# A change to a kernel

A Trainium2 kernel in raw Bass. Each change is traced through the code before it is run; then its result is given, and at the end why.

## The inputs

From the reference program:

~~~python
kernel_name = 'mk_flamingo_gated_d1_seqx_r4_7e32c1'
~~~

The reference program's inputs, by name, type and shape:

~~~text
x: float32 [8, 256, 512]
ctx_2048: float32 [8, 256, 512]
mask_BxSx4224_bf0: bool [8, 256, 1056]
g_xattn: float32 [1]
g_ffn: float32 [1]
L0_xattn_wq: float32 [512, 512]
L0_xattn_wk: float32 [512, 512]
L0_xattn_wv: float32 [512, 512]
L0_xattn_wo: float32 [512, 512]
L0_ffn_gate_w: float32 [64, 512]
L0_ffn_mask_up_w: float32 [8, 512, 8]
L0_ffn_gate_proj_w: float32 [8, 352, 512]
L0_ffn_up_proj_w: float32 [8, 352, 512]
L0_ffn_down_proj_w: float32 [8, 512, 352]
L0_ffn_inv_map: int32 [8, 8]
~~~

## The kernel

This version passes the check below. Parts that the changes do not touch are left out, as marked.

~~~python
from contextlib import ExitStack
import concourse.bass as bass
from concourse import mybir
ALU = mybir.AluOpType
ACT = mybir.ActivationFunctionType
AX = mybir.AxisListType
F32 = mybir.dt.float32
F32R = mybir.dt.float32r
I32 = mybir.dt.int32
P = 128
B, S, D = 8, 256, 512
DT = D // P
ST = S // P
NT = B * ST
N = B * S
KEYS = 2 * S
KT = KEYS // P
BANK = 512
E, G, GS, INNER = 64, 8, 8, 352
# ... lines 20 to 25 left out
QUADS = 2 * UNITS
# ... lines 27 to 32 left out
GROUP_A, GROUP_B, GROUP_C = slice(0, 3), slice(3, 6), slice(6, 8)
# ... lines 34 to 48 left out
def f32(ap):
    return ap.bitcast(F32)
# ... lines 51 to 55 left out
def accumulate(nc, out, pairs):
    for n, (stationary, moving) in enumerate(pairs):
        last = nc.tensor.matmul(out, stationary, moving, start=n == 0, stop=n == len(pairs) - 1)
# ... lines 59 to 61 left out
        self.engine, self.semaphore, self.per_turn = engine, semaphore, per_turn
    def begin(self, turn):
        self.before, self.n = turn * self.per_turn, 0
# ... lines 65 to 72 left out
        self.first = b == 0
        self.second = b == 1
        self.next = b is None or b + 1 < B
        self.back = b is None or b >= 1
        self.route = b is None or b >= 2
# ... lines 78 to 86 left out
def layer_program(nc, x, ctx_nat, ctx_t, w_qkvo, w_gate_up, w_down, mask_up, gate_t, inv_map, gains, out):
    with ExitStack() as stack:
# ... lines 89 to 151 left out
        sums_raw, sums_lo, sums_hi = [], [], []
# ... lines 153 to 168 left out
        kt_hi = a("kt_hi", [P, DT, KEYS], F32R)
        kt_lo = a("kt_lo", [P, DT, KEYS], F32R)
        at_context = a.at
        ctxt_raw = a("ctxt_raw", [P, DT, S], F32)
        ctx_raw = a("ctx_raw", [P, ST, D], F32)
        at_values = a.at
        v_hi = a("v_hi", [P, KT, D], F32R)
        v_lo = a("v_lo", [P, KT, D], F32R)
# ... lines 177 to 182 left out
        pt_lo = a("pt_lo", [P, KT, S], F32R)
        at_probs = a.at
        probs = a("probs", [P, ST, KEYS], F32)
        x2_raw = nc.alloc_sbuf_tensor_at("x2_raw", [P, DT, S], F32, offset=at_probs)
        at_ot = a.at
        ot_hi = a("ot_hi", [P, DT, S], F32R)
        ot_lo = a("ot_lo", [P, DT, S], F32R)
        w_raw = nc.alloc_sbuf_tensor_at("w_raw", [P, 2, DT, D], F32, offset=at_pt)
        x2r_hi = nc.alloc_sbuf_tensor_at("x2r_hi", [P, DT, S], F32R, offset=at_pt)
        x2r_lo = nc.alloc_sbuf_tensor_at("x2r_lo", [P, DT, S], F32R, offset=at_pt + width([P, DT, S]))
# ... lines 193 to 201 left out
        def piece_home(i):
            return i % 2 if i < PIECES else 2
# ... lines 204 to 248 left out
        bank = [stack.enter_context(nc.psum_tensor(f"bank{i}", [P, BANK], F32)) for i in range(8)]
# ... lines 250 to 272 left out
        s_kc_hi, s_kc_lo, s_vc_hi, s_vc_lo = map(sem, ("kc_hi", "kc_lo", "vc_hi", "vc_lo"))
# ... lines 274 to 276 left out
        s_x2, s_x2_hi, s_x2_lo, s_x2_raw = map(sem, ("x2_ready", "x2_hi_done", "x2_lo_done", "x2_raw_done"))
        s_x2_out, s_x2_raw_out, s_scal_out, s_soft_out = map(
# ... lines 279 to 288 left out
        s_piece_sum, s_piece_hi, s_piece_lo, s_piece_out = map(
            sem, ("piece_sums", "piece_hi", "piece_lo", "piece_stored"))
# ... lines 291 to 319 left out
        quads = [Quad(q) for q in range(QUADS)]
        block = stack.enter_context(nc.Block())
        @block.sync
        def _(sp):
# ... lines 324 to 332 left out
            sp.dma_start(ctxt_raw[:], ctx_t[0]).then_inc(s_ctxt_in, 16)
            sp.dma_start(ctx_raw[:], ctx_tiles[0]).then_inc(s_ctx_in, 16)
# ... lines 335 to 338 left out
            def store_x2(r, hi, lo):
                tokens = slice(r * S, (r + 1) * S)
                sp.wait_ge(s_x2_lo, 2 * r + 2)
                sp.dma_start(x2h_dram[:, :, tokens], f32(hi[:])).then_inc(s_x2_out, 16)
                sp.dma_start(x2l_dram[:, :, tokens], f32(lo[:])).then_inc(s_x2_out, 16)
                sp.wait_ge(s_x2_raw, r + 1)
                sp.dma_start(x2_dram[:, :, tokens], x2_raw[:]).then_inc(s_x2_raw_out, 16)
            def store_scalars(r):
                sp.wait_ge(s_scal, r + 1)
                sp.dma_start(scal_rows[r], scal_out[:].rearrange("p t j g -> p (t j g)"),
                             allow_slow_non_contiguous=True).then_inc(s_scal_out, 16)
            def store_soft(r):
                sp.wait_ge(s_st_sb, r + 1)
                sp.dma_start(soft_dram[:, :, r * S:(r + 1) * S], f32(soft_out[:])).then_inc(s_soft_out, 16)
# ... lines 353 to 359 left out
            def load_piece(i):
                first, second, _ = piece_tokens(i)
# ... lines 362 to 365 left out
                sp.wait_ge(s_x2_raw_out, 16 * (second // S + 1))
                for n, at in enumerate((first, second)):
                    sp.dma_start(sums_raw[piece_home(i)][:, n], x2_dram[:, :, at:at + PIECE]).then_inc(s_piece_in[piece_home(i)], 16)
            def store_piece(i):
                _, _, at = piece_tokens(i)
                sp.wait_ge(s_piece_lo, i + 1)
                for dram, part in ((th_dram, sums_hi), (tl_dram, sums_lo)):
                    sp.dma_start(dram[:, :, :, at:at + PIECE].rearrange("p t k n -> p (t k) n"),
                                 f32(part[piece_home(i)][:]).rearrange("p c k n -> p (c k) n")).then_inc(s_piece_out, 16)
            def load_block(s, order):
                which = ORDER[order]
                into = tokens_at(s, order)
                for part, (x2p_dram, tp_dram) in enumerate(((x2h_dram, th_dram), (x2l_dram, tl_dram))):
# ... lines 379 to 385 left out
            for b in range(B):
                if b == B - 1:
                    sp.wait_ge(s_piece_out, 32 * PIECES)
                    load_weights(quads[0])
# ... lines 390 to 392 left out
                if b >= 2:
                    store_x2(b - 2, ot_hi, ot_lo)
                if b >= 3:
                    store_scalars(b - 3)
                if b + 1 < B:
                    sp.wait_ge(s_kc_lo, b + 1)
                    sp.dma_start(ctxt_raw[:], ctx_t[b + 1]).then_inc(s_ctxt_in, 16)
# ... lines 400 to 405 left out
                if b + 1 < B:
                    sp.wait_ge(s_vc_lo, b + 1)
                    sp.dma_start(ctx_raw[:], ctx_tiles[b + 1]).then_inc(s_ctx_in, 16)
# ... lines 409 to 424 left out
            sp.wait_ge(s_kc_lo, B)
            sp.wait_ge(s_vc_lo, B)
            load_weights(quads[1])
# ... lines 428 to 432 left out
            load_weights(quads[2])
# ... lines 434 to 438 left out
            sp.wait_ge(s_scal_out, 16 * (B - 3))
            for j in range(2):
                load_scalars(0, j)
            for quad in quads:
                q, u, j = quad.q, quad.u, quad.j
                if 1 <= q < QUADS - 2:
                    sp.wait_ge(s_fw_lo, 3 * q + 3)
                    load_weights(quads[q + 2])
                if q + 1 < QUADS and not quads[q + 1].first_pass:
                    after = quads[q + 1]
                    sp.wait_ge(s_m3, q)
                    sp.dma_start(f32(a_stack[:, after.j]).rearrange("p m r -> p (m r)"),
                                 a_dram[2 * after.p + after.j]).then_inc(s_a_in[after.j], 16)
# ... lines 452 to 457 left out
                if q == 0:
                    store_x2(B - 2, x2r_hi, x2r_lo)
                if q == 2:
                    store_x2(B - 1, x2r_hi, x2r_lo)
# ... lines 462 to 472 left out
                if q == 21:
                    for order, read in enumerate((s_m1, s_m6)):
# ... lines 475 to 485 left out
                if q == 20:
                    sp.wait_ge(s_soft_out, 16 * B)
                    sp.wait_ge(s_scal_out, 16 * B)
# ... lines 489 to 491 left out
                if q == 21:
                    sp.wait_ge(s_m3, q)
                    load_soft(1, 0)
                    for order, read in enumerate((s_m2, s_p5, s_m7, s_m4)):
# ... lines 496 to 503 left out
                if q in (24, 25):
                    tiles = slice(4 * (q - 24), 4 * (q - 23))
                    sp.wait_ge(s_res, PAIRS * UNIT_TILES - UNIT_TILES + tiles.stop)
                    sp.dma_start(out_tiles[:, tiles, :], xres[:, tiles, :]).then_inc(s_out, 16)
            stores = [slice(UNIT_TILES, UNIT_TILES + 4)] + [slice(t, t + 1) for t in range(UNIT_TILES + 4, NT)]
# ... lines 509 to 513 left out
        def _(pool):
# ... lines 515 to 518 left out
                           base=0, channel_multiplier=0).then_inc(s_const, 1)
            pool.wait_ge(s_const, 1)
            nc.gpsimd.affine_select(out=ident[:], in_=ident[:], compare_op=ALU.not_equal, fill=1.0, base=0,
# ... lines 522 to 535 stand in the diff
            context_lo(1)
            pool.wait_ge(s_mu_hi, 3)
            nc.gpsimd.tensor_tensor(mu[:, :, :, A_REST], mu_raw[:], f32(mu[:, :, :, A_HI]), ALU.subtract).then_inc(s_mu_lo, 1)
            def weight_sums(quad):
                raw = raw_of(quad)
                pool.wait_ge(s_w_in[quad.q % 2], 16 * (quad.q // 2 + 1))
                nc.gpsimd.tensor_tensor(raw[:, W_S1], raw[:, W_U0], raw[:, W_U1], ALU.add).then_inc(s_sums, 1)
                nc.gpsimd.tensor_tensor(raw[:, W_S3], raw[:, W_G0], raw[:, W_U0], ALU.subtract).then_inc(s_sums, 1)
                pool.wait_ge(s_sums, 4 * quad.q + 1)
                nc.gpsimd.tensor_tensor(raw[:, W_S2], raw[:, W_S1], raw[:, W_G0], ALU.subtract).then_inc(s_sums, 1)
                pool.wait_ge(s_sums, 4 * quad.q + 3)
                nc.gpsimd.tensor_tensor(raw[:, W_S4], raw[:, W_G1], raw[:, W_S2], ALU.subtract).then_inc(s_sums, 1)
            def weight_low(quad, n, group):
                pool.wait_ge(s_fw_hi, 3 * quad.q + n + 1)
                nc.gpsimd.tensor_tensor(wgu_lo[:, group], raw_of(quad)[:, group], f32(wgu_hi[:, group]),
                                        ALU.subtract).then_inc(s_fw_lo, 1)
            def piece_sums(i):
                raw = sums_raw[piece_home(i)]
                chunk_0, chunk_1 = raw[:, 0], raw[:, 1]
                low, high = slice(0, 2), slice(2, 4)
                pool.wait_ge(s_piece_in[piece_home(i)], 32 * (i // 2 + 1 if i < PIECES else i - PIECES + 1))
                nc.gpsimd.tensor_tensor(chunk_0[:, low], chunk_1[:, low], chunk_0[:, low],
                                        ALU.subtract).then_inc(s_piece_sum, 1)
                pool.wait_ge(s_piece_sum, 4 * i + 1)
                nc.gpsimd.tensor_tensor(chunk_1[:, low], chunk_1[:, high], chunk_1[:, low],
                                        ALU.subtract).then_inc(s_piece_sum, 1)
                pool.wait_ge(s_piece_sum, 4 * i + 2)
                nc.gpsimd.tensor_tensor(chunk_1[:, high], chunk_1[:, high], chunk_0[:, low],
                                        ALU.subtract).then_inc(s_piece_sum, 1)
                pool.wait_ge(s_piece_sum, 4 * i + 3)
                nc.gpsimd.tensor_tensor(chunk_0[:, high], chunk_0[:, high], chunk_1[:, high],
# ... lines 567 to 584 stand in the diff
                pool.wait_ge(s_wd_hi, 2 * u + j + 1)
                hi, lo = wd_of(u)
                nc.gpsimd.tensor_tensor(lo[:, j], wd_raw[:, j], f32(hi[:, j]), ALU.subtract).then_inc(s_wd_lo, 1)
            def act_low(quad, c):
                hi, lo = at_block(quad.u, quad.j, c)
                pool.wait_ge(s_at_hi, 2 * quad.q + c + 1)
                nc.gpsimd.tensor_tensor(lo, tmp[quad.set][:, SUM_3 if c else ACTED], f32(hi),
                                        ALU.subtract).then_inc(s_at_lo, 1)
            weight_sums(quads[1])
            for quad in quads:
                q = quad.q
                if quad.j == 0 and quad.u >= 2:
                    for j in range(2):
                        wd_low(quad.u - 1, j)
# ... lines 599 to 607 stand in the diff
                    if q == 2:
# ... lines 609 to 616 stand in the diff
                    if q < 3:
                        weight_sums(quads[q + 2])
                    if q in (11, 13, 15, 17):
                        piece_sums(PIECES + (q - 11) // 2)
            for j in range(2):
                wd_low(UNITS - 1, j)
            act_low(quads[-1], 0)
            act_low(quads[-1], 1)
        @block.scalar
        def _(eng):
# ... lines 627 to 632 left out
            def weight_hi(m, j):
                eng.wait_ge(s_win[m][j], 16)
                nc.scalar.copy(half_of(w_hi(m), j), half_of(w_raw_of(m), j)).then_inc(s_w_hi, 1)
            def hi_of(ready, done, value, dst, src):
                eng.wait_ge(ready, value)
                nc.scalar.copy(dst, src).then_inc(done, 1)
            def norm_hi(b):
                for j in range(2):
                    hi_of(s_xnt, s_xnt_hi, 2 * b + j + 1, xnt_hi[:, 2 * j:2 * j + 2, :], bank[2 + j][:])
# ... lines 642 to 650 stand in the diff
            def token_exp(r):
                eng.wait_ge(s_centre, r + 1)
                nc.scalar.activation(prob[:], prob[:], ACT.Exp).then_inc(s_exp_tok, 1)
            def weights_copy(r, at=6):
                eng.wait_ge(s_wet, r + 1)
                nc.scalar.copy(we_t[:], bank[at][0:E, 0:S]).then_inc(s_wet_sb, 1)
# ... lines 657 to 659 left out
            def soft_copies(r):
                soft_half = soft.rearrange("p t (h e) -> p (t h) e", h=2)
                eng.wait_ge(s_soft, r + 1)
                nc.scalar.copy(stack_tok[:].rearrange("p t h (k e) -> p (t h) k e", e=HALF_E)[:, :, 0:3, :],
                               soft_half.unsqueeze(2).broadcast_to([P, 2 * ST, 3, HALF_E])).then_inc(s_soft_hi, 1)
            def soft_t_copy(r):
                eng.wait_ge(s_st, r + 1)
                nc.scalar.copy(soft_out[:], bank[7][:].rearrange("p (h n) -> p h n", h=2)).then_inc(s_st_sb, 1)
            def group_a(quad):
                return GROUP_A if quad.first_pass else GROUP_A_LATER
            def weight_high(quad, n, group):
                eng.wait_ge(s_sums, 4 * quad.q + 4)
                nc.scalar.copy(wgu_hi[:, group], raw_of(quad)[:, group]).then_inc(s_fw_hi, 1)
            def piece_high(i):
                eng.wait_ge(s_piece_sum, 4 * i + 4)
                nc.scalar.copy(sums_hi[piece_home(i)][:], sums_raw[piece_home(i)][:]).then_inc(s_piece_hi, 1)
            def iteration(b, part):
                r = b - 2
                for j in range(2):
                    hi_of(s_q, s_q_hi, 2 * b + j + 1, qt_hi[:, 2 * j:2 * j + 2, :], bank[j][:])
                if part.first:
                    for j in range(2):
# ... lines 682 to 697 stand in the diff
                    soft_exp(b - 3)
                    soft_copies(b - 3)
                if part.route:
                    logits_copy(r)
                if part.route:
                    out_hi(b - 1, stored=b - 1)
# ... lines 704 to 707 left out
                eng.wait_ge(s_ctx_in, 16 * (b + 1))
                nc.scalar.copy(v_hi[:, 0:ST, :], ctx_raw[:]).then_inc(s_vc_hi, 1)
                if part.route:
# ... lines 711 to 716 stand in the diff
                if part.route:
                    eng.wait_ge(s_x2_raw_out, 16 * (b - 1))
                for t in range(ST):
                    eng.wait_ge(s_bias, 2 * b + t + 1)
                    nc.scalar.activation(probs[:, t, :], bank[t][:], ACT.Exp, bias=exp_bias[:, t:t + 1],
                                         scale=SCALE, accum_out=row_sum[:, t:t + 1]).then_inc(s_exp, 1)
                    if part.first and t == 0:
# ... lines 724 to 733 stand in the diff
                    hi_of(s_pt, s_pt_hi, 2 * b + j + 1, pt_hi[:, 2 * j:2 * j + 2, :], bank[6 + j][:])
            for j in range(2):
# ... lines 736 to 741 left out
            nc.scalar.copy(gate_w[:, :, 0, :], gate_raw[:]).then_inc(s_gate_hi, 1)
            for b in range(B):
                iteration(b, Parts(b))
                if b == 1:
                    eng.wait_ge(s_mu, 16)
                    for copied in (A_HI, A_LO, A_HI_2):
                        nc.scalar.copy(mu[:, :, :, copied], mu_raw[:]).then_inc(s_mu_hi, 1)
            def act_high(quad, c):
                q, u, j = quad.q, quad.u, quad.j
                hi, _ = at_block(u, j, c)
# ... lines 752 to 757 left out
                else:
                    eng.wait_ge(s_x2_raw_out, 16 * B)
                nc.scalar.copy(hi, tmp[quad.set][:, SUM_3 if c else ACTED]).then_inc(s_at_hi, 1)
            def late_x2_hi(r, first):
                for j in range(2):
                    hi_of(s_x2, s_x2_hi, 2 * r + j + 1, x2r_hi[:, 2 * j:2 * j + 2, :], bank[first + j][:])
            def down_weights(u):
                hi, _ = wd_of(u)
                eng.wait_ge(s_wd_in, 16 * (u + 1))
                if 1 <= u < UNITS - 1:
# ... lines 768 to 774 stand in the diff
                nc.scalar.preload_act_table(ACT.Exp)
                if tokens is not None:
# ... lines 777 to 781 left out
            def first_sum(quad):
# ... lines 783 to 786 left out
                nc.scalar.copy(tmp[quad.set][:, SUM_1], bank[BANKS[quad.set][0]][:]).then_inc(s_s1, 1)
            for quad in quads:
                q, u, s = quad.q, quad.u, quad.s
                sums = tmp[quad.set]
                psum_a = bank[BANKS[quad.set][0]]
# ... lines 792 to 805 stand in the diff
                    exponentials(tokens=B - 2, groups=B - 3)
                if q == 5:
# ... lines 808 to 828 left out
                if q in (12, 14, 16, 18):
                    piece_high(PIECES + (q - 12) // 2)
                if after:
                    eng.wait_ge(s_m2, q + 1)
# ... lines 833 to 838 stand in the diff
                    down_weights(0)
                eng.wait_ge(s_c11, q + 1)
# ... lines 841 to 843 left out
                if after and q >= 1:
                    eng.wait_ge(s_m7, q + 1)
                    weight_high(after, 1, GROUP_B)
                if q == 0:
# ... lines 848 to 855 stand in the diff
                    eng.wait_ge(s_m3, q + 1)
                    weight_high(after, 2, GROUP_C)
# ... lines 858 to 863 left out
            act_high(quads[-1], 1)
        @block.vector
        def _(dve):
# ... lines 867 to 873 left out
            def rsqrt_of_variance(step, variance, y, width):
                v, z, bits = var_eps[:, 0:width], newton[:, 0:width], seed[:, 0:width]
                step(nc.vector.tensor_scalar(v, variance, EPS, None, ALU.add))
                step(nc.vector.tensor_scalar(bits, v.bitcast(I32), 1, None, ALU.logical_shift_right))
                step(nc.vector.tensor_scalar(bits, bits, -1.0, RSQRT_SEED, ALU.mult, ALU.add))
                step(nc.vector.tensor_copy(y, bits.bitcast(F32)))
                for _ in range(NEWTON):
                    step(nc.vector.tensor_tensor(z, y, y, ALU.mult))
                    step(nc.vector.scalar_tensor_tensor(out=z, in0=z, scalar=-0.5, in1=v, op0=ALU.mult, op1=ALU.mult))
                    step(nc.vector.scalar_tensor_tensor(out=y, in0=z, scalar=1.5, in1=y, op0=ALU.add, op1=ALU.mult))
            def norm_stats(t0, t1):
                for t in range(t0, t1):
                    if t < ST:
                        dve.wait_ge(s_x0[t], 16)
                    last = nc.vector.bn_stats(stats_x[:, t, :], xres[:, t, :])
                step(last)
                for t in range(t0, t1):
                    last = nc.vector.bn_aggr(mv[:, t, :], stats_x[:, t, :])
                step(last)
                rsqrt_of_variance(step, mv[:, t0:t1, 1], rstd[:, t0:t1], t1 - t0)
            def norm_apply(b):
                for t in range(ST):
                    n = ST * b + t
                    nc.vector.tensor_scalar(xn[:, t, :], xres[:, bass.ds(n, 1), :], mv[:, bass.ds(n, 1), 0],
                                            rstd[:, bass.ds(n, 1)], ALU.subtract, ALU.mult).then_inc(s_xn, 1)
            def lo_of(hi_done, done, value, dst, src, hi):
                dve.wait_ge(hi_done, value)
                nc.vector.tensor_tensor(dst, src, f32(hi), ALU.subtract).then_inc(done, 1)
            def norm_lo(b):
                for j in range(2):
                    at = slice(2 * j, 2 * j + 2)
                    lo_of(s_xnt_hi, s_xnt_lo, 2 * b + j + 1, xnt_lo[:, at, :], bank[2 + j][:], xnt_hi[:, at, :])
            def out_lo(b):
                for j in range(2):
                    at = slice(2 * j, 2 * j + 2)
                    lo_of(s_o_hi, s_o_lo, 2 * b + j + 1, ot_lo[:, at, :], bank[4 + j][:], ot_hi[:, at, :])
            def weight_lo(m, j):
                lo_of(s_w_hi, s_w_lo, 2 * m + j + 1, half_of(w_lo(m), j), half_of(w_raw_of(m), j), half_of(w_hi(m), j))
            def residual(b, t, first=4):
# ... lines 913 to 915 left out
                nc.vector.scalar_tensor_tensor(out=row, in0=bank[first + t][:], scalar=out_coef[:, t:t + 1], in1=row,
                                               op0=ALU.mult, op1=ALU.add).then_inc(s_x1, 1)
# ... lines 918 to 922 left out
            def norm2(r):
# ... lines 924 to 926 left out
                for t in range(ST):
                    last = nc.vector.bn_aggr(mv_2[:, t, :], stats_2[:, t, :])
                norm2_step(last)
                rsqrt_of_variance(norm2_step, mv_2[:, :, 1], rstd_2[:], ST)
                norm2_step.end()
                for t in range(ST):
                    n = ST * r + t
                    nc.vector.tensor_scalar(xn[:, t, :], xres[:, bass.ds(n, 1), :], mv_2[:, t, 0:1], rstd_2[:, t:t + 1],
                                            ALU.subtract, ALU.mult).then_inc(s_xn2, 1)
            def per_row(v, n):
                return v.unsqueeze(2).broadcast_to([P, v.shape[1], n])
            def route_centre(r, logits_bank):
# ... lines 939 to 944 left out
                nc.vector.tensor_tensor(prob[:], logits, per_row(tok_max[:], E), ALU.subtract).then_inc(s_centre, 1)
            def route_top(r):
# ... lines 947 to 949 left out
                route(nc.vector.tensor_reduce(tok_sum[:], prob[:], AX.X, ALU.add))
# ... lines 951 to 953 left out
                for t in range(ST):
                    last = nc.vector.max(top8[:, t, :], prob[:, t, :])
                route(last)
                apart()
                for t in range(ST):
                    last = nc.vector.match_replace(rest[:, t, :], top8[:, t, :], prob[:, t, :], 0.0)
                route(last)
                route.end()
                nc.vector.tensor_tensor(rest[:], prob[:], rest[:], ALU.subtract).then_inc(s_we, 1)
# ... lines 963 to 966 left out
            def route_groups(r):
                dve.wait_ge(s_flat_sb, r + 1)
                route = route_step[2]
                route.begin(r)
                route(nc.vector.tensor_scalar(soft, flat, 0.0, NEG_INF, ALU.is_equal, ALU.mult))
                route(nc.vector.tensor_tensor(soft, soft, flat, ALU.add))
                route(nc.vector.tensor_reduce(grp_max[:], soft_group, AX.X, ALU.max))
                nc.vector.tensor_tensor(soft_group, soft_group, per_row(grp_max[:], GS),
                                        ALU.subtract).then_inc(s_gcentre, 1)
            def route_scalars(r):
# ... lines 977 to 979 left out
                route(nc.vector.tensor_reduce(scal_flat, by_group, AX.X, ALU.add))
                nc.vector.tensor_scalar(scal_out[:].rearrange("p t h g -> p (t h g)"), scal_flat,
                                        gain[:, 1:2], None, ALU.mult).then_inc(s_scal, 1)
            def route_shares(r):
                route = route_step[2]
                dve.wait_ge(s_exp_grp, r + 1)
                route(nc.vector.tensor_reduce(grp_sum[:], soft_group, AX.X, ALU.add))
# ... lines 987 to 990 left out
            def route_stack(r):
                dve.wait_ge(s_soft_hi, r + 1)
                nc.vector.tensor_tensor(stack_tok[:, :, :, A_HI_2],
                                        soft.rearrange("p t (h e) -> p t h e", h=2),
                                        f32(stack_tok[:, :, :, A_HI]), ALU.subtract).then_inc(s_stack, 1)
# ... lines 996 to 1000 left out
            def piece_sums(i):
                raw = sums_raw[piece_home(i)]
                chunk_0, chunk_1 = raw[:, 0], raw[:, 1]
                low, high = slice(0, 2), slice(2, 4)
                dve.wait_ge(s_piece_in[piece_home(i)], 32 * (i // 2 + 1 if i < PIECES else i - PIECES + 1))
                nc.vector.tensor_tensor(chunk_0[:, low], chunk_1[:, low], chunk_0[:, low],
                                        ALU.subtract).then_inc(s_piece_sum, 1)
                dve.wait_ge(s_piece_sum, 4 * i + 1)
                nc.vector.tensor_tensor(chunk_1[:, low], chunk_1[:, high], chunk_1[:, low],
                                        ALU.subtract).then_inc(s_piece_sum, 1)
                dve.wait_ge(s_piece_sum, 4 * i + 2)
                nc.vector.tensor_tensor(chunk_1[:, high], chunk_1[:, high], chunk_0[:, low],
                                        ALU.subtract).then_inc(s_piece_sum, 1)
                dve.wait_ge(s_piece_sum, 4 * i + 3)
                nc.vector.tensor_tensor(chunk_0[:, high], chunk_0[:, high], chunk_1[:, high],
                                        ALU.subtract).then_inc(s_piece_sum, 1)
            def iteration(b, part):
                r = b - 2
# ... lines 1019 to 1026 stand in the diff
                key_lo(0)
                if part.route:
                    for j in range(2):
                        at = slice(2 * j, 2 * j + 2)
                        lo_of(s_x2_hi, s_x2_lo, 2 * r + j + 1, ot_lo[:, at, :], bank[4 + j][:], ot_hi[:, at, :])
                key_lo(1)
                if part.stack:
                    route_groups(b - 3)
# ... lines 1035 to 1037 left out
                if part.next and not part.first:
# ... lines 1039 to 1043 left out
                for t in range(ST):
                    lo_of(s_v_hi, s_v_lo, 2 * b + t + 1, v_lo[:, ST + t, :], bank[6 + t][:], v_hi[:, ST + t, :])
                if part.first:
# ... lines 1047 to 1053 stand in the diff
                    dve.wait_ge(s_scores, 2 * b + t + 1)
                    nc.vector.tensor_reduce(neg_max[:, t:t + 1], bank[t][:], AX.X, ALU.max,
                                            negate=True).then_inc(s_max, 1)
                    dve.wait_ge(s_max, 2 * b + t + 1)
                    nc.vector.tensor_scalar(exp_bias[:, t:t + 1], neg_max[:, t:t + 1], SCALE, None,
# ... lines 1059 to 1064 stand in the diff
                    dve.wait_ge(s_scal_out, 16 * (b - 2))
                if part.back:
                    dve.wait_ge(s_coef, b)
# ... lines 1068 to 1072 left out
                if part.back and part.next:
                    norm2(b - 1)
                coefficient(b)
                for j in range(2):
                    at = slice(2 * j, 2 * j + 2)
                    lo_of(s_pt_hi, s_pt_lo, 2 * b + j + 1, pt_lo[:, at, :], bank[6 + j][:], pt_hi[:, at, :])
                if part.first:
# ... lines 1080 to 1098 left out
            step(nc.vector.tensor_tensor(inv_f[:], inv_f[:], inv_neg[:], ALU.add))
            step(nc.vector.tensor_copy(expert_f[:], expert_i[:]))
            step(nc.vector.tensor_scalar(pick[:], inv_f[:], expert_f[:, 0:1], None, ALU.is_equal))
            step(nc.vector.tensor_tensor(fold[:], ident[:, 0:E], ident[:, E:2 * E], ALU.add))
# ... lines 1103 to 1108 left out
            def late_x2_lo(r, first):
                for j in range(2):
                    at = slice(2 * j, 2 * j + 2)
                    lo_of(s_x2_hi, s_x2_lo, 2 * r + j + 1, x2r_lo[:, at, :], bank[first + j][:], x2r_hi[:, at, :])
            def a_tile(quad):
# ... lines 1114 to 1120 left out
                nc.vector.tensor_tensor(scratch[:, DIFF], scratch[:, GATE], scratch[:, UP],
                                        ALU.subtract).then_inc(s_a_diff, 1)
# ... lines 1123 to 1128 left out
                nc.vector.tensor_tensor(a_stack[A_LO, j], scratch[A_LO], f32(a_stack[A_LO, j]),
                                        ALU.subtract).then_inc(s_a_st, 1)
# ... lines 1131 to 1136 left out
            def add_down(n):
# ... lines 1138 to 1140 left out
                nc.vector.tensor_tensor(row, row, bank[6 + t % 2][:], ALU.add).then_inc(s_res, 1)
            def piece_low(i):
                dve.wait_ge(s_piece_hi, i + 1)
                nc.vector.tensor_tensor(sums_lo[piece_home(i)][:], sums_raw[piece_home(i)][:], f32(sums_hi[piece_home(i)][:]),
                                        ALU.subtract).then_inc(s_piece_lo, 1)
            def second_sum(quad):
                q = quad.q
                sums = tmp[quad.set]
                dve.wait_ge(s_s1, q + 1)
                dve.wait_ge(s_m6, q + 1)
                nc.vector.tensor_tensor(sums[:, SUM_2], sums[:, SUM_1], bank[BANKS[quad.set][1]][:],
                                        ALU.add).then_inc(s_s2, 1)
            for quad in quads:
# ... lines 1154 to 1158 left out
                if q != 1:
                    second_sum(quad)
# ... lines 1161 to 1180 left out
                nc.vector.tensor_tensor(sums[:, SUM_3], sums[:, SUM_1], psum_b[:], ALU.add).then_inc(s_s3, 1)
                if q == 0:
                    dve.wait_ge(s_coef, B)
                    for t in range(ST):
                        residual(B - 1, t, first=6)
                dve.wait_ge(s_s3, q + 1)
                dve.wait_ge(s_m5, q + 1)
                nc.vector.tensor_tensor(sums[:, SUM_3], sums[:, SUM_3], psum_c[:], ALU.add).then_inc(s_c22, 1)
                if q == 0:
                    dve.wait_ge(s_x2, NT - 2)
                    norm2(B - 1)
                if q == 1:
# ... lines 1193 to 1201 stand in the diff
                if q == 5:
                    route_shares(B - 3)
                if q == 6:
# ... lines 1205 to 1207 left out
                if q == 8:
                    dve.wait_ge(s_scal_out, 16 * (B - 2))
                    route_groups(B - 2)
# ... lines 1211 to 1216 left out
                if q == 13:
                    dve.wait_ge(s_scal_out, 16 * (B - 1))
                    route_groups(B - 1)
# ... lines 1220 to 1223 left out
                if q == 17:
                    route_stack(B - 1)
                if q in (12, 14, 16, 18):
# ... lines 1227 to 1232 stand in the diff
                scaled(quad, 0, sums[:, ACTED])
# ... lines 1234 to 1240 stand in the diff
                        add_down(below + n)
                dve.wait_ge(s_silu_1, q + 1)
# ... lines 1243 to 1248 stand in the diff
                add_down(n)
        @block.tensor
        def _(pe):
            def mm(out_ap, pairs):
                return accumulate(nc, out_ap, pairs)
            def project_t(m, b0, ready, j):
                for e in (2 * j, 2 * j + 1):
                    last = mm(bank[b0 + e // 2][:, (e % 2) * S:(e % 2 + 1) * S],
                              split_products(lambda k: w_hi(m)[:, k, e * P:(e + 1) * P], lambda k: w_lo(m)[:, k, e * P:(e + 1) * P],
                                             lambda k: xnt_hi[:, k, :], lambda k: xnt_lo[:, k, :], range(DT)))
                    if e % 2:
                        last.then_inc(ready, 1)
            def transposes(src, b0, ready):
                for h in range(DT):
                    for t in range(ST):
                        last = nc.tensor.transpose(bank[b0 + h // 2][:, (h % 2) * S + t * P:(h % 2) * S + (t + 1) * P],
                                                   src[:, t, h * P:(h + 1) * P], ident[:])
                    if h % 2:
                        last.then_inc(ready, 1)
# ... lines 1268 to 1270 left out
            def attend(b, follows_output=False):
                pe.wait_ge(s_pt_lo, 2 * b + 2)
                pe.wait_ge(s_v_lo, 2 * b + 2)
                pe.wait_ge(s_vc_lo, b + 1)
                for d in range(DT):
                    if d == 2 and follows_output:
                        pe.wait_ge(s_x1, ST * b)
                    at = slice(d * P, (d + 1) * P)
                    last = mm(bank[4 + d // 2][:, (d % 2) * S:(d % 2 + 1) * S],
                              split_products(lambda k: v_hi[:, k, at], lambda k: v_lo[:, k, at],
                                             lambda k: pt_hi[:, k, :], lambda k: pt_lo[:, k, :], range(KT)))
                    if d % 2:
                        last.then_inc(s_o, 1)
            def output(t, first=4):
                at = slice(t * P, (t + 1) * P)
                mm(bank[first + t][:], split_products(lambda k: ot_hi[:, k, at], lambda k: ot_lo[:, k, at],
                                                  lambda k: w_hi(3)[:, k, :], lambda k: w_lo(3)[:, k, :],
                                                  range(DT))).then_inc(s_y, 1)
            def values(t):
                at = slice(t * P, (t + 1) * P)
# ... lines 1291 to 1293 left out
            def stack_transposes(r):
                pe.wait_ge(s_stack, r + 1)
                for h in range(2):
                    for t in range(ST):
                        last = nc.tensor.transpose(bank[7][:, h * S + t * P:h * S + (t + 1) * P],
                                                   f32(stack_tok[:, t, h, :]), ident[:])
                last.then_inc(s_st, 1)
            def logits(r, hi, lo, at=6):
                pe.wait_ge(s_x2_lo, 2 * r + 2)
                pe.wait_ge(s_gate_lo, 1)
                for k in range(DT):
                    for n, part in enumerate((hi, lo)):
                        last = nc.tensor.matmul(bank[at][:, 0:S], gate_w[:, k], part(k), start=k + n == 0,
                                                stop=k == DT - 1 and n == 1)
                last.then_inc(s_logit_t, 1)
            def logit_folds(logits_bank):
                for t in range(ST):
                    last = nc.tensor.matmul(bank[logits_bank][:, t * E:(t + 1) * E], logit_t[:, t * P:(t + 1) * P], fold[:],
                                            start=True, stop=True)
                last.then_inc(s_logit, 1)
            def weight_transposes(at=6):
                for t in range(ST):
                    last = nc.tensor.transpose(bank[at][0:E, t * P:(t + 1) * P], rest[:, t, :], ident[:])
                last.then_inc(s_wet, 1)
            def flat_products():
                for t in range(ST):
                    last = nc.tensor.matmul(bank[7][:, t * E:(t + 1) * E], we_t[:, t * P:(t + 1) * P], pick[:],
                                            start=True, stop=True)
                last.then_inc(s_flat, 1)
            def iteration(b, part):
                r = b - 2
                pe.wait_ge(s_xnt_lo, 2 * b + 2)
                if not part.first:
                    pe.wait_ge(s_exp, 2 * b)
                for j in range(2):
                    if part.first:
                        pe.wait_ge(s_w_lo, j + 1)
                    project_t(0, 0, s_q, j)
                if part.first:
# ... lines 1333 to 1337 left out
                    transposes(xn, 4, s_x2)
                project_t(1, 2, s_k, 1)
# ... lines 1340 to 1345 stand in the diff
                    stack_transposes(b - 3)
                if part.route:
                    pe.wait_ge(s_logit_sb, r + 1)
                    pe.wait_ge(s_q_lo, 2 * b + 2)
                if part.first:
# ... lines 1351 to 1361 left out
                pe.wait_ge(s_kc_lo, b + 1)
                if part.route:
                    pe.wait_ge(s_centre, r + 1)
                for t in range(ST):
                    at = slice(t * P, (t + 1) * P)
                    mm(bank[t][:], split_products(lambda k: qt_hi[:, k, at], lambda k: qt_lo[:, k, at],
                                                  lambda k: kt_hi[:, k, :], lambda k: kt_lo[:, k, :],
                                                  range(DT))).then_inc(s_scores, 1)
                    if part.first and t == 0:
                        norm_transposes(1)
                if part.route:
                    pe.wait_ge(s_v_lo, 2 * b + 1)
                    pe.wait_ge(s_we, r + 1)
                    if part.next:
                        norm_transposes(b + 1)
                    weight_transposes()
                elif part.first:
# ... lines 1379 to 1403 left out
            def product(out_bank, weights, quad, order, begins):
# ... lines 1405 to 1409 left out
                for n, (stationary, moving) in enumerate(pairs):
                    last = nc.tensor.matmul(out_bank[:], stationary, moving, start=begins and n == 0,
                                            stop=n == len(pairs) - 1, skip_group_check=True)
                return last
# ... lines 1414 to 1416 left out
            def a_products(quad, out_bank):
                for k in range(DT):
                    gate = W_G0 if k < 2 else W_G1
                    for n, w in enumerate((wgu_hi, wgu_lo)):
                        last = nc.tensor.matmul(out_bank[:, 0:2 * P].rearrange("p (m r) -> p m r", m=2), mu[:, k, quad.j, :],
                                                w[:, gate:gate + 3:2, k % 2, :], start=k + n == 0,
                                                stop=k == DT - 1 and n == 1)
                last.then_inc(s_a, 1)
            def down(n):
                u, t = divmod(n, UNIT_TILES)
                c, at = t // 4, slice(t % 4 * P, (t % 4 + 1) * P)
# ... lines 1428 to 1434 left out
                hi, lo = wd_of(u)
                mm(bank[6 + t % 2][:], split_products(lambda k: blocks[k][0][:, at], lambda k: blocks[k][1][:, at],
                                                      lambda k: hi[:, k, :], lambda k: lo[:, k, :],
                                                      range(2))).then_inc(s_down, 1)
            def late_tokens():
                return lambda k: x2r_hi[:, k, :], lambda k: x2r_lo[:, k, :]
# ... lines 1441 to 1448 left out
            def product_6(quad):
                q, psum_b = quad.q, banks_of(quad)[1]
                if q >= 2:
# ... lines 1452 to 1457 stand in the diff
                if q >= 2:
                    pe.wait_ge(s_c12, q - 1)
# ... lines 1460 to 1474 left out
            def product_7(quad):
                q, psum_b = quad.q, banks_of(quad)[1]
                pe.wait_ge(s_s2, q + 1)
                product(psum_b, W_S3, quad, 4, False).then_inc(s_m7, 1)
# ... lines 1479 to 1500 left out
            quad, after = quads[0], quads[1]
# ... lines 1502 to 1510 left out
            product_7(quad)
            for t in range(ST):
                output(t, first=6)
            soft_products(quad)
            product_4(quad)
            product_1(after)
            product_6(after)
            product_3(quad)
            pe.wait_ge(s_x1, NT)
# ... lines 1520 to 1527 stand in the diff
            transposes(xn, 6, s_x2)
# ... lines 1529 to 1534 stand in the diff
                q = quad.q
                below = 4 * (q - 2)
                early = early_tiles(q)
# ... lines 1538 to 1565 left out
                product_7(quad)
# ... lines 1567 to 1587 left out
def kernel(**inputs):
# ... lines 1589 to 1596 left out
    ctx_t = ctx.transpose(0, 2, 1).reshape(B, DT, P, S).transpose(0, 2, 1, 3)
# ... lines 1598 to 1619 left out
    out = nc.dram_tensor("out", (B, S, D), F32, kind="ExternalOutput").ap()
# ... lines 1621 to 1623 left out
~~~

## The check

Each version is built for the chip and then run in the instruction-level simulator with its race detector on. The run must end, and the outputs must be finite and agree with the reference within bounds. A version can fail by a data race, a semaphore race, a deadlock, NaN or inf, wrong values, a read of memory that it has not written, or a refusal by the build. The simulator fills memory that was never written with NaN and refuses most reads of bytes that still belong to an earlier tile.

## Change 1, to the kernel above

~~~diff
--- before.py
+++ after.py
@@ -522,14 +522,13 @@
                                     pattern=[[-1, P]], channel_multiplier=1).then_inc(s_ident, 1)
             def context_lo(b):
                 pool.wait_ge(s_kc_hi, b + 1)
-                nc.gpsimd.tensor_tensor(kt_lo[:, :, 0:S], ctxt_raw[:], f32(kt_hi[:, :, 0:S]),
-                                        ALU.subtract).then_inc(s_kc_lo, 1)
+                for k in range(DT):
+                    last = nc.gpsimd.tensor_tensor(kt_lo[:, k, 0:S], ctxt_raw[:, k], f32(kt_hi[:, k, 0:S]), ALU.subtract)
+                last.then_inc(s_kc_lo, 1)
                 pool.wait_ge(s_vc_hi, b + 1)
-                nc.gpsimd.tensor_tensor(v_lo[:, 0:ST, :], ctx_raw[:], f32(v_hi[:, 0:ST, :]),
-                                        ALU.subtract).then_inc(s_vc_lo, 1)
-            def x2_whole(r, hi, lo):
-                pool.wait_ge(s_x2_lo, 2 * r + 2)
-                nc.gpsimd.tensor_tensor(x2_raw[:], f32(hi[:]), f32(lo[:]), ALU.add).then_inc(s_x2_raw, 1)
+                for t in range(ST):
+                    last = nc.gpsimd.tensor_tensor(v_lo[:, t, :], ctx_raw[:, t], f32(v_hi[:, t, :]), ALU.subtract)
+                last.then_inc(s_vc_lo, 1)
             pool.wait_ge(s_gate_hi, 1)
             nc.gpsimd.tensor_tensor(gate_w[:, :, 1, :], gate_raw[:], f32(gate_w[:, :, 0, :]), ALU.subtract).then_inc(s_gate_lo, 1)
             context_lo(0)
@@ -567,18 +566,20 @@
                                         ALU.subtract).then_inc(s_piece_sum, 1)
             def piece_low(i):
                 pool.wait_ge(s_piece_hi, i + 1)
-                nc.gpsimd.tensor_tensor(sums_lo[piece_home(i)][:], sums_raw[piece_home(i)][:], f32(sums_hi[piece_home(i)][:]),
-                                        ALU.subtract).then_inc(s_piece_lo, 1)
+                for n in range(2):
+                    for k in (slice(0, 2), slice(2, 4)):
+                        last = nc.gpsimd.tensor_tensor(sums_lo[piece_home(i)][:, n, k], sums_raw[piece_home(i)][:, n, k],
+                                                       f32(sums_hi[piece_home(i)][:, n, k]), ALU.subtract)
+                last.then_inc(s_piece_lo, 1)
             for b in range(2, B):
                 if b == B - 1:
                     weight_sums(quads[0])
-                    for n, group in enumerate((GROUP_A, GROUP_B, GROUP_C)):
-                        weight_low(quads[0], n, group)
-                x2_whole(b - 2, ot_hi, ot_lo)
                 context_lo(b)
                 if b in (5, 6):
                     for i in (2 * (b - 5), 2 * (b - 5) + 1):
                         piece_low(i)
+            for n, group in enumerate((GROUP_A, GROUP_B, GROUP_C)):
+                weight_low(quads[0], n, group)
             def group_a(quad):
                 return GROUP_A if quad.first_pass else GROUP_A_LATER
             def wd_low(u, j):
@@ -599,9 +600,6 @@
                 if q >= 1:
                     act_low(quads[q - 1], 0)
                     act_low(quads[q - 1], 1)
-                if q == 2:
-                    pool.wait_ge(s_x2_raw_out, 16 * (B - 1))
-                    x2_whole(B - 1, x2r_hi, x2r_lo)
                 if q + 1 < QUADS:
                     after = quads[q + 1]
                     weight_low(after, 0, group_a(after))
@@ -609,8 +607,6 @@
                         for j in range(2):
                             wd_low(0, j)
                     weight_low(after, 1, GROUP_B)
-                    if q == 0:
-                        x2_whole(B - 2, x2r_hi, x2r_lo)
                     if 3 <= q < QUADS - 2:
                         weight_sums(quads[q + 2])
                     weight_low(after, 2, GROUP_C)
@@ -642,9 +638,13 @@
             def out_hi(b, stored=None):
                 if stored is not None:
                     eng.wait_ge(s_x2_out, 32 * stored)
-                    eng.wait_ge(s_x2_raw, stored)
                 for j in range(2):
                     hi_of(s_o, s_o_hi, 2 * b + j + 1, ot_hi[:, 2 * j:2 * j + 2, :], bank[4 + j][:])
+            def x2_whole(r, first):
+                for j in range(2):
+                    eng.wait_ge(s_x2_lo, 2 * r + j + 1)
+                    last = nc.scalar.copy(x2_raw[:, 2 * j:2 * j + 2, :], bank[first + j][:])
+                last.then_inc(s_x2_raw, 1)
             def logits_copy(r, at=6):
                 eng.wait_ge(s_logit_t, r + 1)
                 nc.scalar.copy(logit_t[:], bank[at][:, 0:S]).then_inc(s_logit_sb, 1)
@@ -682,16 +682,13 @@
                         weight_hi(3, j)
                 def key_hi(j):
                     hi_of(s_k, s_k_hi, 2 * b + j + 1, kt_hi[:, 2 * j:2 * j + 2, S:KEYS], bank[2 + j][:])
-                if b in (5, 6):
-                    piece_high(2 * (b - 5))
-                if not part.next:
-                    for n, group in enumerate((GROUP_A, GROUP_B, GROUP_C)):
-                        weight_high(quads[0], n, group)
                 key_hi(0)
                 if part.route:
                     for j in range(2):
                         hi_of(s_x2, s_x2_hi, 2 * r + j + 1, ot_hi[:, 2 * j:2 * j + 2, :], bank[4 + j][:])
                 key_hi(1)
+                if part.route:
+                    x2_whole(r, 4)
                 eng.wait_ge(s_ctxt_in, 16 * (b + 1))
                 nc.scalar.copy(kt_hi[:, :, 0:S], ctxt_raw[:]).then_inc(s_kc_hi, 1)
                 if part.stack:
@@ -711,6 +708,9 @@
                     token_exp(r)
                 for t in range(ST):
                     hi_of(s_v, s_v_hi, 2 * b + t + 1, v_hi[:, ST + t, :], bank[6 + t][:])
+                if not part.next:
+                    for n, group in enumerate((GROUP_A, GROUP_B, GROUP_C)):
+                        weight_high(quads[0], n, group)
                 if part.first:
                     eng.wait_ge(s_w_lo, 8)
                     eng.wait_ge(s_gate_lo, 1)
@@ -724,10 +724,11 @@
                         norm_hi(1)
                 if part.route:
                     weights_copy(r)
-                if b in (5, 6):
-                    piece_high(2 * (b - 5) + 1)
                 if part.next and not part.first:
                     norm_hi(b + 1)
+                if b in (5, 6):
+                    piece_high(2 * (b - 5))
+                    piece_high(2 * (b - 5) + 1)
                 if part.stack:
                     eng.wait_ge(s_soft_out, 16 * (b - 2))
                 for j in range(2):
@@ -768,7 +769,6 @@
                     eng.wait_ge(s_down, UNIT_TILES * u)
                 elif u == 0:
                     eng.wait_ge(s_x2_out, 32 * B)
-                    eng.wait_ge(s_x2_raw, B)
                 for j in range(2):
                     nc.scalar.copy(hi[:, j], wd_raw[:, j]).then_inc(s_wd_hi, 1)
             def exponentials(tokens=None, groups=None):
@@ -792,14 +792,14 @@
                 after = quads[q + 1] if q + 1 < QUADS else None
                 if q != 1:
                     first_sum(quad)
+                if q == 1:
+                    logits_copy(B - 2)
                 if q >= 1:
                     act_high(quads[q - 1], 1)
                 if quad.j == 0 and u >= 2:
                     down_weights(u - 1)
                 if q == 0:
                     out_hi(B - 1, stored=B - 2)
-                if q == 1:
-                    logits_copy(B - 2)
                 if q == 2:
                     logits_copy(B - 1)
                 if q == 3:
@@ -833,6 +833,7 @@
                     weight_high(after, 0, group_a(after))
                 if q == 0:
                     late_x2_hi(B - 2, 4)
+                    x2_whole(B - 2, 4)
                     eng.wait_ge(s_m7, q + 1)
                     weight_high(after, 1, GROUP_B)
                 if q == 2:
@@ -848,8 +849,9 @@
                     first_sum(after)
                 if q == 1:
                     eng.wait_ge(s_x2_out, 32 * (B - 1))
-                    eng.wait_ge(s_x2_raw, B - 1)
                     late_x2_hi(B - 1, 6)
+                    eng.wait_ge(s_x2_raw_out, 16 * (B - 1))
+                    x2_whole(B - 1, 6)
                 if q == QUADS - 1:
                     down_weights(UNITS - 1)
                 if after:
@@ -1019,8 +1021,6 @@
                 for j in range(2):
                     at = slice(2 * j, 2 * j + 2)
                     lo_of(s_q_hi, s_q_lo, 2 * b + j + 1, qt_lo[:, at, :], bank[j][:], qt_hi[:, at, :])
-                if b in (5, 6):
-                    piece_sums(2 * (b - 5))
                 def key_lo(j):
                     at = slice(2 * j, 2 * j + 2)
                     lo_of(s_k_hi, s_k_lo, 2 * b + j + 1, kt_lo[:, at, S:KEYS], bank[2 + j][:], kt_hi[:, at, S:KEYS])
@@ -1047,7 +1047,7 @@
                     for j in range(2):
                         weight_lo(3, j)
                 if b in (5, 6):
-                    piece_sums(2 * (b - 5) + 1)
+                    piece_sums(2 * (b - 5))
                 if part.route:
                     route_top(r)
                 for t in range(ST):
@@ -1059,6 +1059,8 @@
                                             ALU.mult).then_inc(s_bias, 1)
                     if part.first and t == 0:
                         norm_lo(1)
+                if b in (5, 6):
+                    piece_sums(2 * (b - 5) + 1)
                 if part.next and not part.first:
                     norm_lo(b + 1)
                 if part.stack:
@@ -1193,9 +1195,6 @@
                     late_x2_lo(B - 1, 6)
                 for n in range(early):
                     add_down(below + n)
-                if q == 2:
-                    dve.wait_ge(s_scal_out, 16 * (B - 3))
-                    route_groups(B - 3)
                 if q == 3:
                     route_scalars(B - 3)
                     route_top(B - 2)
@@ -1227,6 +1226,8 @@
                     piece_low(PIECES + (q - 12) // 2)
                 dve.wait_ge(s_m4, q + 1)
                 nc.vector.tensor_tensor(sums[:, SUM_1], sums[:, SUM_1], psum_b[:], ALU.add).then_inc(s_c21, 1)
+                if q == 0:
+                    second_sum(quads[1])
                 dve.wait_ge(s_c21, q + 1)
                 dve.wait_ge(s_silu_0, q + 1)
                 nc.vector.tensor_tensor(sums[:, ACTED], sums[:, ACTED], sums[:, SUM_1], ALU.mult).then_inc(s_prod, 1)
@@ -1234,7 +1235,6 @@
                 dve.wait_ge(s_m3, q + 1)
                 nc.vector.tensor_tensor(sums[:, SUM_2], sums[:, SUM_2], psum_c[:], ALU.add).then_inc(s_c12, 1)
                 if q == 0:
-                    second_sum(quads[1])
                     a_tile(quads[1])
                 if q >= 2:
                     for n in range(early, 3):
@@ -1243,6 +1243,9 @@
                 dve.wait_ge(s_c22, q + 1)
                 nc.vector.tensor_tensor(sums[:, SUM_3], sums[:, SUM_3], sums[:, SUM_2], ALU.mult).then_inc(s_prod, 1)
                 scaled(quad, 1, sums[:, SUM_3])
+                if q == 2:
+                    dve.wait_ge(s_scal_out, 16 * (B - 3))
+                    route_groups(B - 3)
                 if q >= 2:
                     add_down(below + 3)
             for n in range(UNIT_TILES * (UNITS - 1), UNIT_TILES * UNITS):
@@ -1340,6 +1343,8 @@
                 if part.route:
                     pe.wait_ge(s_pt_lo, 2 * b)
                     logits(r, lambda k: ot_hi[:, k, :], lambda k: ot_lo[:, k, :])
+                if part.route:
+                    pe.wait_ge(s_x2_raw, r + 1)
                 if part.back:
                     attend(b - 1)
                 if part.stack:
@@ -1452,6 +1457,7 @@
                     pe.wait_ge(s_c21, q - 1)
                 if q == 1:
                     pe.wait_ge(s_x2_lo, NT - 2)
+                    pe.wait_ge(s_x2_raw, B - 1)
                 product(psum_b, W_S2, quad, 1, True).then_inc(s_m6, 1)
             def masked_products(quad):
                 q, psum_c = quad.q, banks_of(quad)[2]
@@ -1520,8 +1526,8 @@
             logits(B - 2, *late_tokens())
             product_2(after)
             masked_products(after)
+            product_7(after)
             product_5(after)
-            product_7(after)
             soft_products(after)
             pe.wait_ge(s_logit_sb, B - 1)
             pe.wait_ge(s_xn2, NT)
@@ -1529,6 +1535,7 @@
             product_4(after)
             product_3(after)
             pe.wait_ge(s_x2_lo, NT)
+            pe.wait_ge(s_x2_raw, B)
             logit_folds(7)
             logits(B - 1, *late_tokens())
             for quad in quads[2:]:
~~~

### Trace

1. The diff, hunk by hunk.
   - Pool `context_lo`: split per `k` and per `t`, with the increment on the last piece. Pool `x2_whole` is removed.
   - Pool `piece_low`: four slices. `weight_low(quads[0])` moves behind `context_lo(B-1)`. The pool calls of `x2_whole` go, with the wait on `s_x2_raw_out`.
   - Scalar: `out_hi` loses its `s_x2_raw` wait. A new `x2_whole(r, first)` copies banks `first`, `first+1` to `x2_raw`. `weight_high(quads[0])` and `piece_high` move later. `down_weights` and q 1 lose `s_x2_raw` waits. `logits_copy(B-2)` moves ahead of `act_high`.
   - Vector: `piece_sums` moves later, `second_sum(quads[1])` moves ahead of the `s_c21` wait, and `route_groups(B-3)` moves to the end of q 2.
   - PE: three new waits on `s_x2_raw`. `product_7(after)` now precedes `product_5(after)`.

2. Pool slices. `kt_lo[:, k, 0:S]`, `ctxt_raw[:, k]` and the `kt_hi` slice are all [128, 256]. `v_lo[:, t, :]` and `ctx_raw[:, t]` are [128, 512]. The `sums_*[:, n, k]` slices keep three dims. Does the last increment cover the earlier slices? The Trainium skill's GPSIMD page says that each core starts an instruction after its share of the previous one, and that completion needs all eight cores and landed writes. So it does. No slice reads another's output.

3. `x2_whole` in the main loop, at b=2 (r=0). The copy of bank 4 waits `s_x2_lo >= 1` and that of bank 5 waits `>= 2`, so each vector read of a bank has ended before scalar reads it. PE waits `s_x2_raw >= 1` before `attend(1)` writes banks 4 and 5. At b=7 the values are 11, 12 and 6. Bank contents are fp32, so the copy gives the whole value.

4. `x2_raw` lies on `probs`. Are the old readers done? Scalar has waited `s_pt` through 2b before iteration b, so the transposes of the previous `probs` are complete. The store of r-1 was waited for by the exp step of b-1 (`s_x2_raw_out` 16*(b-2)). At the tail, r=6 is covered by iteration 7's wait for 96, and r=7 by the new wait for 112. Both are ordered.

5. Removed `s_x2_raw` waits. They protected `ot_hi`, `x2r_hi` and `x2r_lo` from the pool's reads, which no longer exist. The SP reads stay covered by `s_x2_out`. PE waits `s_x2_raw` 7 before `product_6(quads[1])` and 8 after `product_3(after)`.

6. Can scalar hang on `s_x2_raw_out` 16*B in `act_high`? That branch cannot be reached for quads 0 or 1: in the old code pool ran `act_low(quads[1], ...)` before producing `s_x2_raw` = 8. The new `x2_whole(B-1, 6)` runs at q 1, ahead of quad 2. The wait for 112 needs `store_x2(B-2)`, whose first two DMAs scalar already awaits as `s_x2_out` 224.

7. Pieces. In b=5, `piece_high(0)` and `piece_high(1)` run after `norm_hi(6)`, and pool takes them after `context_lo(5)`. The old `piece_high(1)` already stood behind both exps and `weights_copy`, so little is added. The SP lines for loads and stores of pieces are partly left out; no printed line forms a cycle.

8. `second_sum(quads[1])` at vector q 0 waits `s_s1 >= 2` and `s_m6 >= 2`. PE issues `product_1(after)` and `product_6(after)` after `product_4(quads[0])`, and the latter needs `s_x2_lo` 14. The printed tail of vector q 0 holds no `late_x2_lo(B-2)`, so it stands earlier. Scalar's `first_sum(after)` follows the `s_c11` wait; lines 841 to 843 are not visible. No printed line makes it wait on vector's later `s_c12`.

9. The swap for quads[1]. `product_7` waits `s_s2 >= 2`, which vector now gives at q 0, and adds to `psum_b` after the sum was read. So its data are ready and no hang follows. What else does `s_m7` release?
   Scalar at q=1: `if after and q >= 1: eng.wait_ge(s_m7, q + 1)` then `weight_high(after, 1, GROUP_B)`. With q=1 and after=quads[2] it waits `s_m7 >= 2`, then writes `wgu_hi[:, 3:6]`. That buffer is shared by all quads, as `weight_high` shows.

10. Does `product_5(quads[1])` read those slices? The groups are A = 0..2, B = 3..5, C = 6..7. A is released by `s_m2`, B by `s_m7`, C by `s_m3`. After the new `product_7(after)`, PE still issues `product_5`, `product_4` and `product_3` for quads[1]. The seven products of this scheme (`W_S1` to `W_S4` built as the sums of a Winograd product) take distinct weight slices, so these three need three slices, while C holds two. Products 4 and 3 already followed 7 in the old order, so they occupy C (`W_U1`, `W_S4`). `W_S1`, the operand of product 5, therefore lies in A or B. The stride `gate:gate + 3:2` makes U0 = G0+2 and U1 = G1+2, which fits A = {G0, S2, U0} and B = {S1, G1, S3} in some order.

11. Is the scalar write held by anything else? Its other gates at q=1 are `s_m2` 2, `s_c11` 2, `s_sums` 12, `logits_copy(B-2)` and `act_high(quads[0], 1)`. `product_2(after)` and the logits precede `product_5`; `s_sums` comes from pool; `act_high` belongs to quad 0. The lines producing `s_c11` are not printed, but the vector's wait `s_m5` stands in the later `s_c22` part. The late x2 step, which follows `product_5` through `transposes(xn, 6, s_x2)`, comes after `weight_high(after, 1, GROUP_B)` in scalar order. Nothing printed orders the write after the reads.

12. Old order closed this: PE completes matmuls in program order, so `s_m7` = 2 meant product 5 had finished. Now it fires while the product-5 matmuls are still to run, and scalar may overwrite the stationary operand in `wgu_hi`. If S1 lay in A instead, `s_m2` would leave it open in both orders, which the passing version excludes.

13. Remaining moves. `route_groups(B-3)` keeps its wait for 80 and precedes `route_scalars` at q 3. `logits_copy(B-2)` needs `logits(B-2)`, which does not depend on `act_high(quads[0], 1)`. The moved `weight_high` and `weight_low` for quads[0] keep their `s_sums` and `s_fw_hi` waits.

14. Weighing. The x2 path, pool slices and piece moves close on printed lines. The swap leaves PE's read of `wgu_hi` in `product_5(quads[1])` unordered against scalar's copy for quads[2]. The slice layout is inferred and `s_c11` is partly unseen, so some doubt stays. The forecast is a data race on `wgu_hi`.

Verdict before the run: it fails with a data race (chance of passing: 24 in 100).

### Result

The version passed the check. It also gave the right result on a Trainium2 chip.

## Why change 1 passed

A near version failed with a data race:

~~~text
PsumBankConflict: PSUM bank conflict (core 0): Activation READ(bank4) and the earlier DVE READ(bank4) both use PSUM bank 4, partitions 0-31, and nothing orders them: the earlier instruction is DVE instruction #158 and engine Activation is only synchronized with DVE instructions through #150.
Prior Instruction I-3464 : DVE TensorTensor wait:S[x2_hi_done]>=1 out=[dt.float32r@ot_lo_114_set:[[1024, 128], [1, 512]]] in=[dt.float32@bank4_set:[[512, 128], [1, 512]], dt.float32@ot_hi_113_set:[[1024, 128], [1, 512]]] op=AluOpType.subtract  update:S[x2_lo_done]++1
[cut]
~~~

From that version to this one:

~~~diff
--- before.py
+++ after.py
@@ -641,6 +641,7 @@
                 for j in range(2):
                     hi_of(s_o, s_o_hi, 2 * b + j + 1, ot_hi[:, 2 * j:2 * j + 2, :], bank[4 + j][:])
-            def x2_whole(first):
+            def x2_whole(r, first):
                 for j in range(2):
+                    eng.wait_ge(s_x2_lo, 2 * r + j + 1)
                     last = nc.scalar.copy(x2_raw[:, 2 * j:2 * j + 2, :], bank[first + j][:])
                 last.then_inc(s_x2_raw, 1)
@@ -688,5 +689,5 @@
                 key_hi(1)
                 if part.route:
-                    x2_whole(4)
+                    x2_whole(r, 4)
                 eng.wait_ge(s_ctxt_in, 16 * (b + 1))
                 nc.scalar.copy(kt_hi[:, :, 0:S], ctxt_raw[:]).then_inc(s_kc_hi, 1)
@@ -833,5 +834,5 @@
                 if q == 0:
                     late_x2_hi(B - 2, 4)
-                    x2_whole(4)
+                    x2_whole(B - 2, 4)
                     eng.wait_ge(s_m7, q + 1)
                     weight_high(after, 1, GROUP_B)
@@ -851,5 +852,5 @@
                     late_x2_hi(B - 1, 6)
                     eng.wait_ge(s_x2_raw_out, 16 * (B - 1))
-                    x2_whole(6)
+                    x2_whole(B - 1, 6)
                 if q == QUADS - 1:
                     down_weights(UNITS - 1)
~~~

The easiest place to break was the new scalar read of PSUM. `x2_whole` copies `bank[first + j]`, and `lo_of` on the vector engine reads the same bank for `s_x2_lo`. Both only follow `s_x2_hi`, so without a further wait the two reads can overlap. The Trainium skill's PSUM page counts two engines reading one bank and quadrant at once as a collision, reads against reads included.

The near version lacked `eng.wait_ge(s_x2_lo, 2 * r + j + 1)`. Its message names an Activation read of bank4 against the DVE subtract that waits `x2_hi_done>=1` and increments `x2_lo_done`, with Activation synchronized only through DVE instruction #150, not #158. At b=2, r=0, j=0, the added wait asks for 1, which is that subtract's own increment. For j=1 it asks for 2, for bank 5.

The other side is closed by `pe.wait_ge(s_x2_raw, r + 1)` before `attend(b - 1)`, which rewrites banks 4 and 5. The SBUF overlay on `probs` is kept by scalar's earlier waits on `s_pt`, for the transposes that read `probs`, and by the waits on `s_x2_raw_out`, for the stores that read `x2_raw`. In the old kernel pool formed `x2_raw` from `hi` and `lo` in SBUF, so this pair of reads did not exist.

The trace in hindsight. Steps 11 and 12 went wrong: step 11 set aside scalar's wait `s_c11` 2, which stands before `weight_high(after, 1, GROUP_B)`. Step 10 placed `W_S1` "in A or B" by inference, since the slot numbers are not printed. Step 12 then dropped A because "the passing version excludes" it, and forecast a race on `wgu_hi` after `product_7(after)` moved before `product_5(after)`. The run reports no such race. The printed text gives the release `eng.wait_ge(s_m7, q + 1)` before `weight_high(after, 1, GROUP_B)`, but no value for any `W_` name. It does not show that `product_5` reads a slice of `GROUP_B`. The print does put `eng.wait_ge(s_m2, q + 1)` directly before `weight_high(after, 0, group_a(after))`, but it gives neither the slices of `GROUP_A_LATER` nor whether quads[2] is a first pass, so step 12's exclusion of A was not established either. What orders or separates these accesses cannot be pinned from the print, and the inference should have remained an open doubt rather than the verdict.

Steps 3 to 5 hold on a recount: `s_x2_lo` 1 and 2 at r=0, `s_x2_raw` 7 and 8 at the tail, `s_x2_raw_out` 96 and 112. Step 3 had already closed the risk that the near version's run exposed.

To carry over. When a copy on a second engine is added to a PSUM bank that another engine also reads, check that something orders the two reads, since read against read on one bank and quadrant also collides. Where buffer slots are not printed, a guessed layout does not establish that two accesses overlap.
